# A change to a kernel

A Trainium2 kernel in Tile. Each change is traced through the code before it is run; then its result is given, and at the end why.

## The inputs

The reference program's inputs, by name, type and shape:

~~~text
L0_attn_x: float32 [8, 512, 256]
L0_attn_w_gate: float32 [256, 4]
L0_attn_w_q: float32 [256, 128]
L0_attn_w_k: float32 [4, 256, 128]
L0_attn_w_v: float32 [4, 256, 256]
L0_attn_w_gk1: float32 [4, 256, 16]
L0_attn_w_gk2: float32 [4, 16, 128]
L0_attn_b_gk: float32 [4, 128]
L0_attn_w_ks: float32 [256, 128]
L0_attn_w_vs: float32 [256, 256]
L0_attn_w_gk1s: float32 [256, 16]
L0_attn_w_gk2s: float32 [16, 128]
L0_attn_b_gks: float32 [128]
L0_attn_w_g: float32 [256, 256]
L0_attn_w_o: float32 [256, 256]
L0_attn_norm_w: float32 [64]
L0_ffn_Ws: float32 [256, 8]
L0_ffn_bs: float32 [8]
L0_ffn_W1: float32 [8, 256, 1024]
L0_ffn_b1: float32 [8, 1024]
L0_ffn_W2: float32 [8, 1024, 256]
L0_ffn_b2: float32 [8, 256]
~~~

## The kernel

This version passes the check below. Parts that the changes do not touch are left out, as marked.

~~~python
from contextlib import ExitStack
import concourse.bass as bass
import concourse.tile as tile
from concourse import mybir
from concourse._compat import with_exitstack
F32 = mybir.dt.float32
I32 = mybir.dt.int32
AF = mybir.ActivationFunctionType
ALU = mybir.AluOpType
AX = mybir.AxisListType
P = 128
B, S, D = 8, 512, 256
NC = S // P
HS = S // 2
NT = B * NC
N = B * S
H, HK, HV = 4, 32, 64
DK, DV = H * HK, H * HV
M = 4
NS = M + 1
LOW = 16
CAP = S // 2
MT = CAP // P
GATE_NORM = 16.0
EPS = 1e-5
LN_TINY = -87.33654
CH = 64
NCH = S // CH
REACH = 70.0
TALL = 750.0
WIDEST = D**0.5
BLOCKS = [P >> i for i in range(7)]
NL = len(BLOCKS)
KEEP_CH = NL * P // 2 + P
E, F = 8, 1024
K = N // E
NJ = K // P
NF = F // P
ROW = D + E
ONE_ROW = 96
ROUNDS = (7, 8)
# ... lines 42 to 55 stand in the diff
    ("i32", 32),
    ("token", NT),
    ("apart", S),
    ("spread64", P),
    ("tile_of", M * MT),
    ("of16", 16),
    ("first_row", M),
    ("flip", 3),
    ("enough", 3),
    ("ones_up", 3 * ROUNDS[0]),
# ... lines 66 to 71 stand in the diff
    _AT[_name] = (_W, _W + _n)
    _W += _n
def _constants():
    import numpy as np
    r = np.arange(P)
    s, t = r[:, None], r[None, :]
    c = {
        "ident": s == t,
        "cum": s <= t,
        "from_t": s >= t,
        "ones": np.ones((P, P)),
        "same": s // 16 == t // 16,
        "rows_before": (s // 16 == t // 16) & (s < t),
        "by32": s % 32 == t % 32,
        "quarter": np.arange(16)[None, :] // NJ == s // 32,
        "heads": (s // HK) == (np.arange(DV)[None, :] // HV),
        "head": (s // HK) == np.arange(H)[None, :],
        "lower": np.tile((np.arange(M)[None, :] < np.arange(M)[:, None]).reshape(1, -1), (P, 1)),
        "i16": np.tile(np.arange(16)[None, :], (P, 1)),
        "i32": np.tile(np.arange(32)[None, :], (P, 1)),
# ... lines 92 to 98 left out
    flip = np.array([1.0, 1.0, -1.0])
    c["flip"] = np.tile(flip, (P, 1))
    c["enough"] = np.tile([K - 0.5, K - 0.5, 2.0 * K - N - 1.0], (P, 1))
    for part, n, unit in zip(("up", "low"), ROUNDS, UNITS):
        steps = unit * 4.0 ** np.arange(n - 1, -1, -1)[:, None]
        c[f"ones_{part}"] = np.tile((steps * flip).reshape(-1), (P, 1))
        c[f"add_{part}"] = np.tile((steps * np.array([1.0, 2.0, -3.0]) + unit * np.array([0, 0, 0.5])).reshape(-1), (P, 1))
    pairs = []
# ... lines 107 to 113 left out
def kernel_body(
# ... lines 115 to 134 left out
    W1,
    b1,
    W2,
    b2,
    consts,
    pairs,
    out,
):
    nc = tc.nc
    PSUM = bass.MemoryType.PSUM
    out_rows = out.rearrange("b s d -> (b s) d")
    cpool = ctx.enter_context(tc.tile_pool(name="cpool", bufs=1))
    dpool = ctx.enter_context(tc.tile_pool(name="dpool", bufs=1, space=bass.MemoryType.DRAM))
    mm = ctx.enter_context(tc.tile_pool(name="mm", bufs=4, space=PSUM))
    acc = ctx.enter_context(tc.tile_pool(name="acc", bufs=2, space=PSUM))
    def bank(name):
# ... lines 151 to 160 stand in the diff
    ident, ones = C("ident"), C("ones")
    mhalf = cpool.tile([P, H * NC], F32, name="mhalf")
    nc.gpsimd.memset(mhalf, -0.5)
    rows = dpool.tile([N, ROW], F32, name="rows")
    rows_v = rows.rearrange("(n p) f -> p n f", p=P)
    prob = cpool.tile([P, 2, E, NT // 2], F32, name="prob")
# ... lines 167 to 173 left out
    def layernorm(pool, src, dst, name):
        st = pool.tile([P, NC, 6], F32, tag="ln_st", name=f"ln_st_{name}")
        mv = pool.tile([P, NC, 2], F32, tag="ln_mv", name=f"ln_mv_{name}")
        for c in range(NC):
            nc.vector.bn_stats(st[:, c, :], src[:, c, :])
# ... lines 179 to 184 left out
    def transposed(dst, src, name, bank=aux):
        for k in range(2):
            tp = bank(f"tp_{name}_{k}")
            for c in range(NC):
                nc.tensor.transpose(tp[:, c * P : (c + 1) * P], src[:, c, k * P : (k + 1) * P], ident)
            if k == 0:
                nc.vector.tensor_copy(dst[:, k, :], tp)
            else:
                nc.scalar.copy(dst[:, k, :], tp)
    wp = ctx.enter_context(tc.tile_pool(name="wp", bufs=1))
# ... lines 195 to 197 left out
    wq = wp.tile([P, 2, DK], F32, name="wq")
# ... lines 199 to 203 left out
    wk = wp.tile([P, 2, NS, DK], F32, name="wk")
    wv = wp.tile([P, 2, NS, DV], F32, name="wv")
    for m in (M, *range(M)):
        low, up2, bias = (w_gk1[m], w_gk2[m], b_gk[m]) if m < M else (w_gk1s, w_gk2s, b_gks)
        nc.scalar.dma_start(out=wgk1[:, :, m, :], in_=low.rearrange("(k p) r -> p k r", p=P))
        nc.scalar.dma_start(out=wgk2[:, m, :], in_=up2)
        nc.scalar.dma_start(out=bgk[:, m : m + 1], in_=bias.unsqueeze(1))
        nc.sync.dma_start(
            out=wk[:, :, m, :], in_=(w_k[m] if m < M else w_ks).rearrange("(k p) f -> p k f", p=P)
        )
        nc.sync.dma_start(
            out=wv[:, :, m, :], in_=(w_v[m] if m < M else w_vs).rearrange("(k p) f -> p k f", p=P)
        )
    wo = wp.tile([P, 2, D], F32, name="wo")
    nc.scalar.dma_start(out=wo, in_=w_o.rearrange("(k p) f -> p k f", p=P))
    nw = wp.tile([P, 1], F32, name="nw")
    for i in range(P // HV):
        nc.scalar.dma_start(out=nw[i * HV : (i + 1) * HV, :], in_=norm_w.unsqueeze(1))
    nc.vector.tensor_scalar(wo, wo, nw, None, ALU.mult)
    wsel = wp.tile([P, 2, E], F32, name="wsel")
# ... lines 224 to 229 stand in the diff
        return t
    def gate_and_logits(bp, sp, up, b, xnT):
        gate = bp.tile([P, NC, DV], F32, tag="gate", name=f"gate_{b}")
        lg = sp.tile([P, NC, M], F32, tag="lg", name=f"lg_{b}")
        for c in range(NC):
            gp = aux(f"gp_{b}_{c}")
            for k in range(2):
                nc.tensor.matmul(
                    gp[:, : DV + M],
# ... lines 239 to 243 left out
            nc.scalar.copy(gate[:, c, :], gp[:, :DV])
            nc.vector.tensor_copy(lg[:, c, :], gp[:, DV : DV + M])
        for i in range(2):
            ls = up.tile([P, NC // 2 * DV], F32, tag="sq", name=f"ls_{b}_{i}")
# ... lines 248 to 255 left out
    def routing(sp, b, lg):
# ... lines 257 to 268 left out
        lower = C("lower").unsqueeze(1).to_broadcast([P, NC, M * M])
# ... lines 270 to 302 left out
    def head_norms(sp, up, b, halves):
        ms = sp.tile([P, NC, H], F32, tag="ms", name=f"ms_{b}")
        for i in range(NC // 2):
            sq = up.tile([P, 2, DV], F32, tag="sq", name=f"sq_{b}_{i}")
# ... lines 307 to 314 left out
    def projected_out(up, b, xt, halves, gate, ri):
        for i in range(NC // 2):
# ... lines 317 to 332 left out
            yp = aux(f"yp_{b}_{i}")
# ... lines 334 to 381 left out
    NG = 1 + M // 2
    far = cpool.tile([P, B * NG * NCH], F32, name="far")
    squares = cpool.tile([P, 2 * NS + 1], F32, name="squares")
    def attention_by_chunks():
        with ExitStack() as actx:
            wc = actx.enter_context(tc.tile_pool(name="wc", bufs=1))
            bp = actx.enter_context(tc.tile_pool(name="bp", bufs=2))
            sp = actx.enter_context(tc.tile_pool(name="sp", bufs=2))
            up = actx.enter_context(tc.tile_pool(name="up", bufs=2))
            xp = actx.enter_context(tc.tile_pool(name="xp", bufs=3))
            xs = {0: load_x(xp, 0)}
            at = [wc.tile([P, NCH // 2, H, CH], F32, name=f"at{i}") for i in range(2)]
            for t in at:
                nc.gpsimd.memset(t, 0.0)
            zero = wc.tile([1, D], F32, name="zero")
# ... lines 397 to 402 stand in the diff
                for k in range(2):
                    nc.tensor.transpose(tp[:LOW, k * P : (k + 1) * P], wgk1[:, k, m, :], ident)
                w1t = up.tile([LOW, 2 * P], F32, tag="w1t", name=f"w1t_{m}")
                nc.vector.tensor_copy(w1t, tp[:LOW, : 2 * P])
                fp_ = bank(f"wgkp_{m}")
                for k in range(2):
                    nc.tensor.matmul(
                        fp_[:, k * DK : (k + 1) * DK],
# ... lines 411 to 415 left out
                nc.vector.tensor_copy(wgk[:, :, m, :], fp_[:, : 2 * DK].rearrange("p (k f) -> p k f", k=2))
            def places(b, kept, rw, minus):
                pos = sp.tile([P, NC, M], I32, tag="pos", name=f"pos_{b}")
                nc.vector.tensor_scalar(pos, minus, -1.0, -1.0, ALU.mult, ALU.add)
                pa = sp.tile([P, NC, M], I32, tag="pa", name=f"pa_{b}")
# ... lines 421 to 423 left out
                i16 = C("i16").unsqueeze(1).to_broadcast([P, NC * M, 16])
                oa = sp.tile([P, NC, M * 16], F32, tag="oa", name=f"oa_{b}")
# ... lines 426 to 431 left out
                ob = sp.tile([P, NC, M * 16], F32, tag="ob", name=f"ob_{b}")
# ... lines 433 to 441 left out
                who = aux(f"whoc_{b}")
# ... lines 443 to 462 left out
                pick = sp.tile([P, M * MT, 16], F32, tag="pick", name=f"pick_{b}")
# ... lines 464 to 494 left out
            nc.vector.tensor_scalar(row_of, C("token")[:, :NC], 1.0, None, ALU.add)
# ... lines 496 to 536 left out
            class Group:
# ... lines 538 to 613 left out
                def scores(self):
# ... lines 615 to 618 left out
                    for h0 in range(0, H, 2):
                        sc = [bank(f"sc_{u}_{h}") for h in range(h0, h0 + 2)]
                        for c in range(NCH):
                            i, p = c % 2, c // 2
                            for r in range(2):
                                lo = c * CH + r * CH // 2
                                for h in range(h0, h0 + 2):
                                    hs = slice(h * HK, (h + 1) * HK)
                                    js = slice(i * CH + r * CH // 2, i * CH + (r + 1) * CH // 2)
                                    queries = qa[hs, c * CH : (c + 1) * CH].rearrange("p (r t) -> p r t", r=2)
                                    if r == 1:
                                        queries = queries[:, 1:2, :].to_broadcast([HK, 2, CH // 2])
                                    nc.tensor.matmul(
                                        sc[h - h0][js, p * CH : (p + 1) * CH].rearrange("p (r t) -> p r t", r=2),
                                        lhsT=ka[hs, lo : lo + CH // 2],
                                        rhs=queries,
                                        start=True,
                                        stop=True,
                                    )
# ... lines 638 to 644 stand in the diff
                    for n in range(NC):
                        nc.tensor.transpose(tp[:, n * P : (n + 1) * P], ka[:, n * P : (n + 1) * P], ident)
                    self.kn = kn = up.tile([P, S], F32, tag="kn", name=f"kn_{u}")
                    nc.scalar.copy(kn, tp)
                def outputs(self):
                    u, runs, kn, vals, wm, wh, a, qa = self.u, self.runs, self.kn, self.vals, self.wm, self.wh, self.a, self.qa
                    b, gi = self.b, self.gi
                    kv = [bank(f"kv_{u}_{i}") for i in range(2)]
                    for run in runs:
                        for c in run[:-1]:
                            i, p = c % 2, c // 2
                            for h in range(H):
                                hs = slice(h * HK, (h + 1) * HK)
                                nc.tensor.matmul(
                                    kv[i][hs, p * HV : (p + 1) * HV],
                                    lhsT=kn[i * CH : (i + 1) * CH, p * P + h * HK : p * P + (h + 1) * HK],
                                    rhs=vals[i * CH : (i + 1) * CH, p, h * HV : (h + 1) * HV],
# ... lines 662 to 665 left out
                    st = up.tile([P, NCH - 1, H, HV], F32, tag="st", name=f"st_{u}")
# ... lines 667 to 684 left out
                    for h in range(H):
                        for c in range(NCH):
                            i, p = c % 2, c // 2
                            js = slice(i * CH, (i + 1) * CH)
                            nc.tensor.matmul(
# ... lines 690 to 694 left out
                                skip_group_check=True,
                            )
                    for run in runs:
                        for c in run[1:]:
                            i, p = c % 2, c // 2
                            nc.tensor.matmul(
                                op[p // 2][i * CH : (i + 1) * CH, p % 2, :],
                                lhsT=qa[:, c * CH : (c + 1) * CH],
                                rhs=st[:, c - 1].rearrange("p h v -> p (h v)"),
                                start=False,
                                stop=True,
                                skip_group_check=True,
                            )
                    og = bp.tile([P, NC, DV], F32, tag="o_s" if gi == 0 else "o_m", name=f"o_{u}")
                    for i in range(NC // 2):
                        nc.scalar.copy(og[:, 2 * i : 2 * i + 2, :], op[i])
                    if gi == 0:
                        state[b]["o"] = og
                    else:
# ... lines 714 to 719 stand in the diff
            routed(0)
            groups[0].decays()
            groups[0].keys_and_queries()
            for g in groups:
                nxt = groups[g.i + 1] if g.i + 1 < len(groups) else None
                if nxt:
                    nxt.decays()
                g.scores()
# ... lines 728 to 733 stand in the diff
                        normed(later)
                    if prev >= 0:
                        combined(prev)
# ... lines 737 to 742 left out
                elif prev >= 0:
                    expert_inputs(bp, sp, prev, state[prev]["x"])
            q = state[B - 1]
# ... lines 746 to 761 stand in the diff
            bp = actx.enter_context(tc.tile_pool(name="bpb", bufs=2))
            sp = actx.enter_context(tc.tile_pool(name="spb", bufs=2))
            up = actx.enter_context(tc.tile_pool(name="upb", bufs=1))
            xp = actx.enter_context(tc.tile_pool(name="xpb", bufs=3))
            xs = {0: load_x(xp, 0)}
            wgk2b = wb_.tile([ONE_ROW + 1, NS, DK], F32, name="wgk2b")
            nc.gpsimd.memset(wgk2b, 0.0)
            for m in range(NS):
# ... lines 770 to 775 stand in the diff
            low_t = [wb_.tile([ONE_ROW + 1, S], F32, name=f"low_t{i}") for i in range(2)]
            for t in at + qbd + low_t:
                nc.gpsimd.memset(t, 0.0)
# ... lines 779 to 781 left out
            for b in range(B):
                if b + 1 < B:
                    xs[b + 1] = load_x(xp, b + 1)
                xt = xs.pop(b)
                xn = bp.tile([P, NC, D], F32, tag="xn", name=f"xnb_{b}")
# ... lines 787 to 790 left out
                kept, rw, _ = routing(sp, b, lg)
# ... lines 792 to 827 left out
                for m in range(NS):
# ... lines 829 to 841 left out
                    nc.scalar.activation(lz, lz, AF.Ln, bias=1.0)
                    g = up.tile([P, NC, DK], F32, tag="g", name=f"g_{u}")
                    gf = g.rearrange("p c f -> p (c f)")
                    nc.vector.scalar_tensor_tensor(gf, zp, 0.0, lz, ALU.min, ALU.subtract)
                    if m < M:
                        nc.gpsimd.tensor_tensor(g, g, kept16[:, :, m : m + 1].to_broadcast([P, NC, DK]), ALU.mult)
                    else:
# ... lines 849 to 855 stand in the diff
                        nc.scalar.copy(d[:, NL, :], gc[:, i * HS : (i + 1) * HS])
                        for l, size in enumerate(BLOCKS):
                            cum = d[:, NL, :].rearrange("p (n t) -> p n t", t=size)
                            rel = d[:, l, :].rearrange("p (n t) -> p n t", t=size)
                            mid = cum[:, :, size // 2 - 1 : size // 2].to_broadcast([P, HS // size, size // 2])
                            nc.vector.tensor_tensor(rel[:, :, : size // 2], mid, cum[:, :, : size // 2], ALU.subtract)
                            nc.vector.tensor_tensor(rel[:, :, size // 2 :], cum[:, :, size // 2 :], mid, ALU.subtract)
                        cum = d[:, NL, :].rearrange("p (n t) -> p n t", t=P)
                        nc.vector.tensor_tensor(
                            d[:, NL + 1, :].rearrange("p (n t) -> p n t", t=P),
                            cum[:, :, P - 1 : P].to_broadcast([P, HS // P, P]),
                            cum,
                            ALU.subtract,
# ... lines 869 to 871 left out
                    kp = bank(f"kp_{u}")
# ... lines 873 to 899 left out
                    qb = qbd[(b * NS + m) % n_q]
                    for h in range(H):
                        hs = slice(h * HK, (h + 1) * HK)
# ... lines 903 to 906 left out
                    tp = bank(f"ktp_{u}")
                    for c in range(NC - 1):
                        nc.tensor.transpose(tp[:, c * P : (c + 1) * P], kt[:, c * P : (c + 1) * P], ident)
# ... lines 910 to 912 left out
                    for c in range(NC - 1):
                        if c % 2 == 0:
                            kv = bank(f"kv_{u}_{c}")
# ... lines 916 to 922 stand in the diff
                        state.append(st)
                    for c in range(NC):
                        cs = slice(c * P, (c + 1) * P)
                        rel = dec[c // 2][:, :NL, (c % 2) * P : (c % 2 + 1) * P]
                        kd = up.tile([P, NL, P], F32, tag="kd", name=f"kd_{u}_{c}")
                        nc.gpsimd.tensor_tensor(kd, keys[:, cs].unsqueeze(1).to_broadcast([P, NL, P]), rel, ALU.mult)
                        qd = up.tile([P, NL, H, P // 2], F32, tag="qd", name=f"qd_{u}_{c}")
                        for l, size in enumerate(BLOCKS):
# ... lines 931 to 933 left out
                            eng.tensor_tensor(
                                qd[:, l].rearrange("p h (n t) -> p h n t", t=half),
                                qb[:, :, cs].rearrange("p h (n t) -> p h n t", t=size)[:, :, :, half:],
                                second.unsqueeze(1).to_broadcast([P, H, n, half]),
# ... lines 938 to 941 left out
                        for l, size in enumerate(BLOCKS):
                            n, half = P // size, size // 2
                            if l % 2 == 0:
                                ap = bank(f"ap_{u}_{c}_{l}")
# ... lines 946 to 949 left out
                                rhs=qd[:, l].rearrange("p h t -> p (h t)"),
                                start=True,
                                stop=True,
# ... lines 953 to 959 stand in the diff
                                sc.rearrange("p (h n t) -> p h n t", h=H, t=half),
                            )
                        sc = ap[:, 256 : 256 + H]
# ... lines 963 to 969 stand in the diff
                        for h in range(H):
                            nc.tensor.matmul(
                                o[:, h * HV : (h + 1) * HV],
# ... lines 973 to 975 left out
                                stop=(m == NS - 1 and c == 0 and h == H - 1),
                                skip_group_check=True,
                            )
                        if c > 0:
                            nc.tensor.matmul(
                                o,
                                lhsT=qt[:, c * P : (c + 1) * P],
                                rhs=state[c],
                                start=False,
                                stop=(m == NS - 1),
# ... lines 986 to 1201 stand in the diff
    "L0_attn_w_q",
    "L0_attn_w_k",
    "L0_attn_w_v",
    "L0_attn_w_gk1",
# ... lines 1206 to 1223 left out
def kernel(**inputs):
# ... lines 1225 to 1229 left out
    consts, pairs = _constants()
# ... lines 1231 to 1244 left out
~~~

## The check

Each version is built for the chip and then run in the instruction-level simulator with its race detector on. The run must end, and the outputs must be finite and agree with the reference within bounds. A version can fail by a data race, a semaphore race, a deadlock, NaN or inf, wrong values, a read of memory that it has not written, or a refusal by the build. The simulator fills memory that was never written with NaN and refuses most reads of bytes that still belong to an earlier tile. Tile gives a tile its slot at its first write; tiles of one tag take their slots in the order in which the code first writes them, while other ready work may be reordered; a deadlock over slots is found when the kernel is built.

## Change 1, to the kernel above

~~~diff
--- before.py
+++ after.py
@@ -42,14 +42,12 @@
 UNITS = (1.0, 2.0**-16)
 _WIDTHS = [
     ("ident", P),
-    ("cum", P),
     ("from_t", P),
     ("ones", P),
     ("same", P),
     ("rows_before", P),
     ("by32", P),
     ("quarter", 16),
-    ("heads", DV),
     ("head", H),
     ("lower", M * M),
     ("i16", 16),
@@ -66,6 +64,8 @@
     ("ones_low", 3 * ROUNDS[1]),
     ("add_up", 3 * ROUNDS[0]),
     ("add_low", 3 * ROUNDS[1]),
+    ("cum", P),
+    ("heads", DV),
 ]
 _AT, _W = {}, 0
 for _name, _n in _WIDTHS:
@@ -151,10 +151,11 @@
         return mm.tile([P, 512], F32, tag="mm", name=name)
     def aux(name):
         return mm.tile([P, 512], F32, tag="aux", bufs=2, name=name)
-    cst = cpool.tile([P, _W], F32, name="cst")
-    nc.sync.dma_start(out=cst, in_=consts)
-    keep = cpool.tile([P, KEEP_CH + CH], I32, name="keep")
-    nc.scalar.dma_start(out=keep, in_=pairs)
+    n_first = _AT["cum"][0]
+    cst = cpool.tile([P, n_first], F32, name="cst")
+    nc.sync.dma_start(out=cst, in_=consts[:, :n_first])
+    keep = cpool.tile([P, CH], I32, name="keep")
+    nc.scalar.dma_start(out=keep, in_=pairs[:, KEEP_CH:])
     def C(name):
         lo, hi = _AT[name]
         return cst[:, lo:hi]
@@ -224,6 +225,9 @@
     nc.scalar.dma_start(out=wsel, in_=Ws.rearrange("(k p) e -> p k e", p=P))
     bsel = wp.tile([P, E], F32, name="bsel")
     nc.scalar.dma_start(out=bsel, in_=bs.partition_broadcast(P))
+    b1r = wp.tile([E * NF, P], F32, name="b1r")
+    nc.scalar.dma_start(out=b1r, in_=b1.rearrange("e (k p) -> (e k) p", p=P))
+    b1s = cpool.tile([P, E * NF], F32, name="b1s")
     def load_x(pool, b):
         t = pool.tile([P, NC, D], F32, tag="x", name=f"x_{b}")
         nc.sync.dma_start(out=t, in_=x[b].rearrange("(c p) d -> p c d", p=P))
@@ -397,6 +401,9 @@
             nc.gpsimd.memset(zero, 0.0)
             nbgk = wc.tile([P, NS], F32, name="nbgk")
             nc.vector.tensor_scalar(nbgk, bgk, -1.0, None, ALU.mult)
+            b1p = bank("b1p")
+            nc.tensor.transpose(b1p[:, : E * NF], b1r, ident[: E * NF, : E * NF])
+            nc.vector.tensor_copy(b1s, b1p[:, : E * NF])
             wgk = wc.tile([P, 2, NS, DK], F32, name="wgk")
             for m in (M, *range(M)):
                 tp = bank(f"w1t_{m}")
@@ -638,7 +645,7 @@
                         for h in range(h0, h0 + 2):
                             nc.vector.copy_predicated(
                                 a[:, :, h, :],
-                                keep[:, KEEP_CH:].unsqueeze(1).to_broadcast([P, NCH // 2, CH]),
+                                keep.unsqueeze(1).to_broadcast([P, NCH // 2, CH]),
                                 sc[h - h0][:, : NCH // 2 * CH].rearrange("p (n t) -> p n t", t=CH),
                             )
                     tp = bank(f"ktp_{u}")
@@ -714,6 +721,17 @@
                         nc.sync.dma_start(
                             out=state[b]["yrows"][1 + (gi - 1) * S : 1 + gi * S, :].rearrange("(n p) f -> p n f", p=P), in_=og
                         )
+            def weight_squares():
+                for m in range(NS):
+                    for i, w in enumerate((wk[:, :, m, :], wv[:, :, m, :])):
+                        sq = up.tile([P, 2 * DV], F32, tag="sq", name=f"wsq_{m}_{i}")
+                        n = DV * (i + 1)
+                        sqv = sq[:, :n].rearrange("p (k f) -> p k f", k=2)
+                        nc.scalar.activation(sqv, w, AF.Square, accum_out=squares[:, 2 * m + i : 2 * m + i + 1])
+                sq = up.tile([P, 2 * DV], F32, tag="sq", name="wsq_q")
+                nc.scalar.activation(
+                    sq[:, : 2 * DK].rearrange("p (k f) -> p k f", k=2), wq, AF.Square, accum_out=squares[:, 2 * NS :]
+                )
             n_used = 0
             groups = [Group(i) for i in range(B * NG)]
             normed(0)
@@ -728,6 +746,8 @@
                 if nxt:
                     nxt.keys_and_queries()
                 g.outputs()
+                if g.i == NG:
+                    weight_squares()
                 prev, later = g.b - 1, g.b + 1
                 if g.gi == 0:
                     if later < B:
@@ -746,16 +766,6 @@
             combined(B - 1)
             projected_out(up, B - 1, q["x"], q["halves"], q["gate"], q["ri"])
             expert_inputs(bp, sp, B - 1, q["x"])
-            for m in range(NS):
-                for i, w in enumerate((wk[:, :, m, :], wv[:, :, m, :])):
-                    sq = up.tile([P, 2 * DV], F32, tag="sq", name=f"wsq_{m}_{i}")
-                    n = DV * (i + 1)
-                    sqv = sq[:, :n].rearrange("p (k f) -> p k f", k=2)
-                    nc.scalar.activation(sqv, w, AF.Square, accum_out=squares[:, 2 * m + i : 2 * m + i + 1])
-            sq = up.tile([P, 2 * DV], F32, tag="sq", name="wsq_q")
-            nc.scalar.activation(
-                sq[:, : 2 * DK].rearrange("p (k f) -> p k f", k=2), wq, AF.Square, accum_out=squares[:, 2 * NS :]
-            )
     def attention_by_blocks():
         with ExitStack() as actx:
             wb_ = actx.enter_context(tc.tile_pool(name="wb", bufs=1))
@@ -770,6 +780,11 @@
                 up2, bias = (w_gk2[m], b_gk[m : m + 1, :]) if m < M else (w_gk2s, b_gks.unsqueeze(0))
                 nc.scalar.dma_start(out=wgk2b[m * LOW : (m + 1) * LOW, m, :], in_=up2)
                 nc.scalar.dma_start(out=wgk2b[ONE_ROW : ONE_ROW + 1, m, :], in_=bias)
+            more = wb_.tile([P, P + DV], F32, name="more")
+            nc.sync.dma_start(out=more, in_=consts[:, n_first:])
+            cum_c, heads_c = more[:, :P], more[:, P:]
+            keep_b = wb_.tile([P, KEEP_CH], I32, name="keep_b")
+            nc.scalar.dma_start(out=keep_b, in_=pairs[:, :KEEP_CH])
             n_at, n_q = 3, 2
             at = [wb_.tile([P, H, P], F32, name=f"atb{i}") for i in range(n_at)]
             qbd = [wb_.tile([P, H, S], F32, name=f"qbd{i}") for i in range(n_q)]
@@ -849,7 +864,7 @@
                         nc.gpsimd.tensor_scalar(gf, gf, 1.0 / GATE_NORM, None, ALU.mult)
                     gc = bank(f"gc_{u}")
                     for c in range(NC):
-                        nc.tensor.matmul(gc[:, c * P : (c + 1) * P], lhsT=g[:, c, :], rhs=C("cum"), start=True, stop=True)
+                        nc.tensor.matmul(gc[:, c * P : (c + 1) * P], lhsT=g[:, c, :], rhs=cum_c, start=True, stop=True)
                     dec = []
                     for i in range(2):
                         d = up.tile([P, NL + 2, HS], F32, tag="dec", bufs=2, name=f"dec_{u}_{i}")
@@ -916,7 +931,7 @@
                         add = kv[:, (c % 2) * DV : (c % 2 + 1) * DV]
                         nc.tensor.matmul(add, lhsT=kn[:, c * P : (c + 1) * P], rhs=vals[c][:, m, :], start=True, stop=True)
                         st = up.tile([P, DV], F32, tag=f"st{c}", name=f"st_{u}_{c}")
-                        nc.vector.tensor_tensor(st, add, C("heads"), ALU.mult)
+                        nc.vector.tensor_tensor(st, add, heads_c, ALU.mult)
                         if c > 0:
                             end = dec[c // 2][:, NL, (c % 2 + 1) * P - 1 : (c % 2 + 1) * P]
                             nc.vector.scalar_tensor_tensor(st, state[c], end, st, ALU.mult, ALU.add)
@@ -953,7 +968,7 @@
                             )
                             nc.vector.copy_predicated(
                                 a.rearrange("p h (n t) -> p h n t", t=size)[:, :, :, half:],
-                                keep[:, l * P // 2 : (l + 1) * P // 2]
+                                keep_b[:, l * P // 2 : (l + 1) * P // 2]
                                 .rearrange("p (n t) -> p n t", t=half)
                                 .unsqueeze(1)
                                 .to_broadcast([P, H, n, half]),
@@ -963,7 +978,7 @@
                         nc.tensor.matmul(sc, lhsT=qk[:, c * P : (c + 1) * P], rhs=C("head"), start=True, stop=True)
                         nc.vector.copy_predicated(
                             a,
-                            keep[:, NL * P // 2 : KEEP_CH].unsqueeze(1).to_broadcast([P, H, P]),
+                            keep_b[:, NL * P // 2 : KEEP_CH].unsqueeze(1).to_broadcast([P, H, P]),
                             sc.unsqueeze(2).to_broadcast([P, H, P]),
                         )
                         o = op[c // 2][:, c % 2, :]
@@ -986,216 +1001,221 @@
                                 skip_group_check=True,
                             )
                 finish(bp, sp, up, b, xt, op, gate)
+    def experts(way, beside=None):
+        with ExitStack() as ectx:
+            tk = ectx.enter_context(tc.tile_pool(name=f"tk{way}", bufs=1))
+            lw = ectx.enter_context(tc.tile_pool(name=f"lw{way}", bufs=3))
+            fp = ectx.enter_context(tc.tile_pool(name=f"fp{way}", bufs=2))
+            yo = ectx.enter_context(tc.tile_pool(name=f"yo{way}", bufs=4))
+            def load_expert(e):
+                w1 = lw.tile([P, 2, F], F32, tag="w1", name=f"w1_{e}{way}")
+                nc.sync.dma_start(out=w1, in_=W1[e].rearrange("(k p) f -> p k f", p=P))
+                w2 = lw.tile([P, NF, D], F32, tag="w2", name=f"w2_{e}{way}")
+                nc.sync.dma_start(out=w2, in_=W2[e].rearrange("(k p) d -> p k d", p=P))
+                return w1, w2
+            weights = {e: load_expert(e) for e in range(2)}
+            b2s = tk.tile([P, E, D], F32, name=f"b2s{way}")
+            nc.sync.dma_start(out=b2s, in_=b2.partition_broadcast(P))
+            pt = bank(f"pt{way}")
+            for i in range(2):
+                nc.tensor.transpose(pt[:, i * P : (i + 1) * P], prob[:, i].rearrange("p e n -> p (e n)"), ident)
+            bits = tk.tile([P, 2 * P], I32, name=f"bits{way}")
+            nc.vector.tensor_copy(bits.bitcast(F32), pt[:, : 2 * P])
+            half_bits = tk.tile([P, 2, 2 * P], I32, name=f"half_bits{way}")
+            nc.vector.tensor_scalar(half_bits[:, 0], bits, 16, None, ALU.arith_shift_right)
+            nc.vector.tensor_scalar(half_bits[:, 1], bits, 0xFFFF, None, ALU.bitwise_and)
+            upper = tk.tile([P, 2 * P], F32, name=f"upper{way}")
+            nc.vector.tensor_copy(upper, half_bits[:, 0])
+            lower = tk.tile([P, 2 * P], F32, name=f"lower{way}")
+            nc.vector.tensor_scalar(lower, half_bits[:, 1], UNITS[1], None, ALU.mult)
+            def kth_largest(v, part, n):
+                t = fp.tile([P, 1], F32, tag="t", name=f"t_{part}{way}")
+                nc.vector.memset(t, 0.0)
+                cand = C(f"add_{part}")[:, 0:3]
+                for i in range(n):
+                    step = UNITS[part == "low"] * 4.0 ** (n - 1 - i)
+                    u = f"{part}_{i}"
+                    seen = fp.tile([P, 2, 2 * P], F32, tag="seen", name=f"seen_{u}{way}")
+                    count = fp.tile([P, 3], F32, tag="count", name=f"count_{u}{way}")
+                    nc.scalar.activation(seen[:, 1], v, AF.Sign, bias=cand[:, 2:3], accum_out=count[:, 2:3])
+                    for j in range(2):
+                        nc.vector.tensor_scalar(
+                            seen[:, 0], v, cand[:, j : j + 1], None, ALU.is_ge, ALU.add, accum_out=count[:, j : j + 1]
+                        )
+                    if i + 1 < n:
+                        base = fp.tile([P, 3], F32, tag="base", name=f"base_{u}{way}")
+                        nc.vector.scalar_tensor_tensor(
+                            base, C("flip"), t, C(f"add_{part}")[:, 3 * (i + 1) : 3 * (i + 2)], ALU.mult, ALU.add
+                        )
+                    total = bank(f"total_{u}{way}")
+                    nc.tensor.matmul(total[:, :3], lhsT=C("same"), rhs=count, start=True, stop=True)
+                    ok = fp.tile([P, 3], F32, tag="ok", name=f"ok_{u}{way}")
+                    digit = fp.tile([P, 1], F32, tag="digit", name=f"digit_{u}{way}")
+                    nc.vector.scalar_tensor_tensor(
+                        ok, total[:, :3], 1.0, C("enough"), ALU.mult, ALU.is_ge, accum_out=digit
+                    )
+                    if i + 1 < n:
+                        cand = fp.tile([P, 3], F32, tag="cand", name=f"cand_{u}{way}")
+                        nc.vector.scalar_tensor_tensor(
+                            cand, C(f"ones_{part}")[:, 3 * i : 3 * (i + 1)], digit, base, ALU.mult, ALU.add
+                        )
+                    nt = fp.tile([P, 1], F32, tag="t", name=f"t_{u}{way}")
+                    nc.vector.scalar_tensor_tensor(nt, digit, step, t, ALU.mult, ALU.add)
+                    t = nt
+                return t
+            top = kth_largest(upper, "up", ROUNDS[0])
+            nc.vector.scalar_tensor_tensor(lower, upper, top, lower, ALU.subtract, ALU.add)
+            low = kth_largest(lower, "low", ROUNDS[1])
+            taken = tk.tile([P, 2 * P], F32, name=f"taken{way}")
+            rhs_a = tk.tile([P, 2], F32, name=f"rhs_a{way}")
+            nc.vector.tensor_scalar(taken, lower, low, None, ALU.is_gt, ALU.add, accum_out=rhs_a[:, 0:1])
+            equal = tk.tile([P, 2 * P], F32, name=f"equal{way}")
+            nc.vector.tensor_scalar(equal, lower, low, None, ALU.is_equal)
+            nth = tk.tile([P, 2 * P], F32, name=f"nth{way}")
+            one = ones[:, 0:1].to_broadcast([P, 2 * P])
+            for i in range(2):
+                ts = slice(i * P, (i + 1) * P)
+                nc.vector.tensor_tensor_scan(nth[:, ts], one[:, ts], equal[:, ts], 0.0, ALU.mult, ALU.add)
+            nc.vector.tensor_tensor(rhs_a[:, 1:2], rhs_a[:, 0:1], nth[:, P - 1 : P], ALU.add)
+            rhs_b = tk.tile([P, 2], F32, name=f"rhs_b{way}")
+            nc.vector.tensor_copy(rhs_b, nth.rearrange("p (i t) -> p i t", i=2)[:, :, P - 1])
+            room = bank(f"room{way}")
+            nc.tensor.matmul(room[:, :2], lhsT=C("same"), rhs=rhs_a, start=True, stop=False)
+            nc.tensor.matmul(room[:, :2], lhsT=C("rows_before"), rhs=rhs_b, start=False, stop=True)
+            limit = tk.tile([P, 2], F32, name=f"limit{way}")
+            nc.vector.tensor_scalar(limit, room[:, :2], -1.0, float(K), ALU.mult, ALU.add)
+            for i in range(2):
+                ts = slice(i * P, (i + 1) * P)
+                nc.vector.scalar_tensor_tensor(equal[:, ts], nth[:, ts], limit[:, i : i + 1], equal[:, ts], ALU.is_le, ALU.mult)
+            nc.vector.tensor_tensor(taken, taken, equal, ALU.add)
+            nc.vector.tensor_tensor_scan(nth, one, taken, 0.0, ALU.mult, ALU.add)
+            first = bank(f"first{way}")
+            nc.tensor.matmul(first[:, :1], lhsT=C("rows_before"), rhs=nth[:, 2 * P - 1 :], start=True, stop=True)
+            first_s = tk.tile([P, 1], F32, name=f"first_s{way}")
+            nc.vector.tensor_copy(first_s, first[:, :1])
+            nc.vector.scalar_tensor_tensor(nth, nth, first_s, taken, ALU.add, ALU.mult)
+            by_token = bank(f"by_token{way}")
+            for i in range(2):
+                nc.tensor.transpose(by_token[:, i * P : (i + 1) * P], nth[:, i * P : (i + 1) * P], ident)
+            place = tk.tile([P, 2, E, NT // 2], I32, name=f"place{way}")
+            nc.vector.tensor_scalar(place.rearrange("p i e n -> p (i e n)"), by_token[:, : 2 * P], -1.0, None, ALU.add)
+            place_a = tk.tile([P, 2, E, NT // 2], I32, name=f"place_a{way}")
+            nc.vector.tensor_scalar(place_a, place, 5, None, ALU.arith_shift_right)
+            place_b = tk.tile([P, 2, E, NT // 2], I32, name=f"place_b{way}")
+            nc.vector.tensor_scalar(place_b, place, 31, None, ALU.bitwise_and)
+            idx = tk.tile([P, E * NJ], I32, name=f"idx{way}")
+            def find_tokens(e):
+                oa = fp.tile([P, NT, 16], F32, tag="oa", name=f"oa_{e}{way}")
+                ob = fp.tile([P, NT, 32], F32, tag="ob", name=f"ob_{e}{way}")
+                h = NT // 2
+                for i in range(2):
+                    nc.vector.tensor_tensor(
+                        oa[:, i * h : (i + 1) * h],
+                        place_a[:, i, e].unsqueeze(2).to_broadcast([P, h, 16]),
+                        C("i16").unsqueeze(1).to_broadcast([P, h, 16]),
+                        ALU.is_equal,
+                    )
+                    nc.vector.tensor_tensor(
+                        ob[:, i * h : (i + 1) * h],
+                        place_b[:, i, e].unsqueeze(2).to_broadcast([P, h, 32]),
+                        C("i32").unsqueeze(1).to_broadcast([P, h, 32]),
+                        ALU.is_equal,
+                    )
+                nc.vector.tensor_tensor(oa, oa, C("token").unsqueeze(2).to_broadcast([P, NT, 16]), ALU.mult)
+                who = bank(f"who_{e}{way}")
+                for n in range(NT):
+                    j = n % 4
+                    nc.tensor.matmul(
+                        who[j * 32 : (j + 1) * 32, :16],
+                        lhsT=ob[:, n, :],
+                        rhs=oa[:, n, :],
+                        start=(n < 4),
+                        stop=(n >= NT - 4),
+                        skip_group_check=True,
+                    )
+                whos = fp.tile([P, 16], F32, tag="whos", name=f"whos_{e}{way}")
+                nc.vector.tensor_copy(whos, who[:, :16])
+                sprd = bank(f"sprd_{e}{way}")
+                nc.tensor.matmul(sprd[:, :16], lhsT=C("by32"), rhs=whos, start=True, stop=True)
+                pick = fp.tile([P, 16], F32, tag="pick", name=f"pick_{e}{way}")
+                nc.vector.tensor_tensor(pick, sprd[:, :16], C("quarter"), ALU.mult)
+                idx_f = fp.tile([P, NJ], F32, tag="idx_f", name=f"idx_f_{e}{way}")
+                nc.vector.tensor_reduce(idx_f, pick.rearrange("p (u i) -> p i u", u=4), AX.X, ALU.add)
+                nc.vector.tensor_copy(idx[:, e * NJ : (e + 1) * NJ], idx_f)
+            def gather(e):
+                xg = fp.tile([P, NJ, ROW], F32, tag="xg", name=f"xg_{e}{way}")
+                for j in range(NJ):
+                    i = e * NJ + j
+                    nc.gpsimd.indirect_dma_start(
+                        out=xg[:, j, :],
+                        out_offset=None,
+                        in_=rows,
+                        in_offset=bass.IndirectOffsetOnAxis(ap=idx[:, i : i + 1], axis=0),
+                    )
+                return xg
+            xgs = {}
+            for e in range(3):
+                find_tokens(e)
+                if e < 2:
+                    xgs[e] = gather(e)
+            for e in range(E):
+                if e + 2 < E:
+                    weights[e + 2] = load_expert(e + 2)
+                if e + 3 < E:
+                    find_tokens(e + 3)
+                if e > 0 and e + 1 < E:
+                    xgs[e + 1] = gather(e + 1)
+                if e == E // 2 and beside:
+                    beside()
+                w1, w2 = weights.pop(e)
+                xg = xgs.pop(e)
+                xgT = fp.tile([P, 2, K], F32, tag="xgT", name=f"xgT_{e}{way}")
+                transposed(xgT, xg, f"e{e}{way}")
+                hT = fp.tile([P, NF, K], F32, tag="hT", name=f"hT_{e}{way}")
+                for f in range(NF):
+                    hp = bank(f"hp_{e}_{f}{way}")
+                    for k in range(2):
+                        nc.tensor.matmul(
+                            hp, lhsT=w1[:, k, f * P : (f + 1) * P], rhs=xgT[:, k, :], start=(k == 0), stop=(k == 1)
+                        )
+                    nc.scalar.activation(hT[:, f, :], hp, AF.Gelu_apprx_tanh, bias=b1s[:, e * NF + f : e * NF + f + 1])
+                for j in range(NJ):
+                    yp = aux(f"eyp_{e}_{j}{way}")
+                    for f in range(NF):
+                        nc.tensor.matmul(
+                            yp[:, :D],
+                            lhsT=hT[:, f, j * P : (j + 1) * P],
+                            rhs=w2[:, f, :],
+                            start=(f == 0),
+                            stop=(f == NF - 1),
+                        )
+                    y = yo.tile([P, D], F32, tag="y", name=f"y_{e}_{j}{way}")
+                    nc.vector.tensor_tensor(y, yp[:, :D], b2s[:, e, :], ALU.add)
+                    nc.vector.tensor_scalar(y, y, xg[:, j, D + e : D + e + 1], None, ALU.mult)
+                    i = e * NJ + j
+                    nc.gpsimd.indirect_dma_start(
+                        out=out_rows,
+                        out_offset=bass.IndirectOffsetOnAxis(ap=idx[:, i : i + 1], axis=0),
+                        in_=y,
+                        in_offset=None,
+                        compute_op=ALU.add,
+                    )
+    bad = cpool.tile([P, 2], F32, name="bad")
+    bad_i = cpool.tile([P, 1], I32, name="bad_i")
+    def first_way_failed():
+        nc.vector.tensor_reduce(bad[:, 0:1], far, AX.X, ALU.max)
+        nc.vector.tensor_scalar(bad[:, 0:1], bad[:, 0:1], REACH * GATE_NORM, None, ALU.is_gt)
+        nc.vector.tensor_reduce(bad[:, 1:2], squares, AX.X, ALU.add)
+        n_bad = bank("n_bad")
+        nc.tensor.matmul(n_bad[:, :2], lhsT=ones, rhs=bad, start=True, stop=True)
+        nc.vector.tensor_scalar(bad[:, 1:2], n_bad[:, 1:2], (TALL / WIDEST) ** 2, None, ALU.is_gt)
+        nc.vector.tensor_tensor(bad_i, n_bad[:, 0:1], bad[:, 1:2], ALU.add)
     attention_by_chunks()
-    bad = cpool.tile([P, 2], F32, name="bad")
-    nc.vector.tensor_reduce(bad[:, 0:1], far, AX.X, ALU.max)
-    nc.vector.tensor_scalar(bad[:, 0:1], bad[:, 0:1], REACH * GATE_NORM, None, ALU.is_gt)
-    nc.vector.tensor_reduce(bad[:, 1:2], squares, AX.X, ALU.add)
-    n_bad = bank("n_bad")
-    nc.tensor.matmul(n_bad[:, :2], lhsT=ones, rhs=bad, start=True, stop=True)
-    nc.vector.tensor_scalar(bad[:, 1:2], n_bad[:, 1:2], (TALL / WIDEST) ** 2, None, ALU.is_gt)
-    bad_i = cpool.tile([P, 1], I32, name="bad_i")
-    nc.vector.tensor_tensor(bad_i, n_bad[:, 0:1], bad[:, 1:2], ALU.add)
+    experts("", first_way_failed)
     n = nc.values_load(bad_i[0:1, 0:1], min_val=0, max_val=P + 1)
     with tc.If(n > 0):
         attention_by_blocks()
-    tk = ctx.enter_context(tc.tile_pool(name="tk", bufs=1))
-    lw = ctx.enter_context(tc.tile_pool(name="lw", bufs=3))
-    fp = ctx.enter_context(tc.tile_pool(name="fp", bufs=2))
-    yo = ctx.enter_context(tc.tile_pool(name="yo", bufs=4))
-    def load_expert(e):
-        w1 = lw.tile([P, 2, F], F32, tag="w1", name=f"w1_{e}")
-        nc.sync.dma_start(out=w1, in_=W1[e].rearrange("(k p) f -> p k f", p=P))
-        w2 = lw.tile([P, NF, D], F32, tag="w2", name=f"w2_{e}")
-        nc.sync.dma_start(out=w2, in_=W2[e].rearrange("(k p) d -> p k d", p=P))
-        return w1, w2
-    weights = {e: load_expert(e) for e in range(2)}
-    b1s = tk.tile([P, E, NF], F32, name="b1s")
-    nc.scalar.dma_start(out=b1s, in_=b1.rearrange("e (k p) -> p e k", p=P))
-    b2s = tk.tile([P, E, D], F32, name="b2s")
-    nc.scalar.dma_start(out=b2s, in_=b2.partition_broadcast(P))
-    pt = bank("pt")
-    for i in range(2):
-        nc.tensor.transpose(pt[:, i * P : (i + 1) * P], prob[:, i].rearrange("p e n -> p (e n)"), ident)
-    bits = tk.tile([P, 2 * P], I32, name="bits")
-    nc.vector.tensor_copy(bits.bitcast(F32), pt[:, : 2 * P])
-    half_bits = tk.tile([P, 2, 2 * P], I32, name="half_bits")
-    nc.vector.tensor_scalar(half_bits[:, 0], bits, 16, None, ALU.arith_shift_right)
-    nc.vector.tensor_scalar(half_bits[:, 1], bits, 0xFFFF, None, ALU.bitwise_and)
-    upper = tk.tile([P, 2 * P], F32, name="upper")
-    nc.vector.tensor_copy(upper, half_bits[:, 0])
-    lower = tk.tile([P, 2 * P], F32, name="lower")
-    nc.vector.tensor_scalar(lower, half_bits[:, 1], UNITS[1], None, ALU.mult)
-    def kth_largest(v, part, n):
-        t = fp.tile([P, 1], F32, tag="t", name=f"t_{part}")
-        nc.vector.memset(t, 0.0)
-        cand = C(f"add_{part}")[:, 0:3]
-        for i in range(n):
-            step = UNITS[part == "low"] * 4.0 ** (n - 1 - i)
-            u = f"{part}_{i}"
-            seen = fp.tile([P, 2, 2 * P], F32, tag="seen", name=f"seen_{u}")
-            count = fp.tile([P, 3], F32, tag="count", name=f"count_{u}")
-            nc.scalar.activation(seen[:, 1], v, AF.Sign, bias=cand[:, 2:3], accum_out=count[:, 2:3])
-            for j in range(2):
-                nc.vector.tensor_scalar(
-                    seen[:, 0], v, cand[:, j : j + 1], None, ALU.is_ge, ALU.add, accum_out=count[:, j : j + 1]
-                )
-            if i + 1 < n:
-                base = fp.tile([P, 3], F32, tag="base", name=f"base_{u}")
-                nc.vector.scalar_tensor_tensor(
-                    base, C("flip"), t, C(f"add_{part}")[:, 3 * (i + 1) : 3 * (i + 2)], ALU.mult, ALU.add
-                )
-            total = bank(f"total_{u}")
-            nc.tensor.matmul(total[:, :3], lhsT=C("same"), rhs=count, start=True, stop=True)
-            ok = fp.tile([P, 3], F32, tag="ok", name=f"ok_{u}")
-            digit = fp.tile([P, 1], F32, tag="digit", name=f"digit_{u}")
-            nc.vector.scalar_tensor_tensor(
-                ok, total[:, :3], 1.0, C("enough"), ALU.mult, ALU.is_ge, accum_out=digit
-            )
-            if i + 1 < n:
-                cand = fp.tile([P, 3], F32, tag="cand", name=f"cand_{u}")
-                nc.vector.scalar_tensor_tensor(
-                    cand, C(f"ones_{part}")[:, 3 * i : 3 * (i + 1)], digit, base, ALU.mult, ALU.add
-                )
-            nt = fp.tile([P, 1], F32, tag="t", name=f"t_{u}")
-            nc.vector.scalar_tensor_tensor(nt, digit, step, t, ALU.mult, ALU.add)
-            t = nt
-        return t
-    top = kth_largest(upper, "up", ROUNDS[0])
-    nc.vector.scalar_tensor_tensor(lower, upper, top, lower, ALU.subtract, ALU.add)
-    low = kth_largest(lower, "low", ROUNDS[1])
-    taken = tk.tile([P, 2 * P], F32, name="taken")
-    rhs_a = tk.tile([P, 2], F32, name="rhs_a")
-    nc.vector.tensor_scalar(taken, lower, low, None, ALU.is_gt, ALU.add, accum_out=rhs_a[:, 0:1])
-    equal = tk.tile([P, 2 * P], F32, name="equal")
-    nc.vector.tensor_scalar(equal, lower, low, None, ALU.is_equal)
-    nth = tk.tile([P, 2 * P], F32, name="nth")
-    one = ones[:, 0:1].to_broadcast([P, 2 * P])
-    for i in range(2):
-        ts = slice(i * P, (i + 1) * P)
-        nc.vector.tensor_tensor_scan(nth[:, ts], one[:, ts], equal[:, ts], 0.0, ALU.mult, ALU.add)
-    nc.vector.tensor_tensor(rhs_a[:, 1:2], rhs_a[:, 0:1], nth[:, P - 1 : P], ALU.add)
-    rhs_b = tk.tile([P, 2], F32, name="rhs_b")
-    nc.vector.tensor_copy(rhs_b, nth.rearrange("p (i t) -> p i t", i=2)[:, :, P - 1])
-    room = bank("room")
-    nc.tensor.matmul(room[:, :2], lhsT=C("same"), rhs=rhs_a, start=True, stop=False)
-    nc.tensor.matmul(room[:, :2], lhsT=C("rows_before"), rhs=rhs_b, start=False, stop=True)
-    limit = tk.tile([P, 2], F32, name="limit")
-    nc.vector.tensor_scalar(limit, room[:, :2], -1.0, float(K), ALU.mult, ALU.add)
-    for i in range(2):
-        ts = slice(i * P, (i + 1) * P)
-        nc.vector.scalar_tensor_tensor(equal[:, ts], nth[:, ts], limit[:, i : i + 1], equal[:, ts], ALU.is_le, ALU.mult)
-    nc.vector.tensor_tensor(taken, taken, equal, ALU.add)
-    nc.vector.tensor_tensor_scan(nth, one, taken, 0.0, ALU.mult, ALU.add)
-    first = bank("first")
-    nc.tensor.matmul(first[:, :1], lhsT=C("rows_before"), rhs=nth[:, 2 * P - 1 :], start=True, stop=True)
-    first_s = tk.tile([P, 1], F32, name="first_s")
-    nc.vector.tensor_copy(first_s, first[:, :1])
-    nc.vector.scalar_tensor_tensor(nth, nth, first_s, taken, ALU.add, ALU.mult)
-    by_token = bank("by_token")
-    for i in range(2):
-        nc.tensor.transpose(by_token[:, i * P : (i + 1) * P], nth[:, i * P : (i + 1) * P], ident)
-    place = tk.tile([P, 2, E, NT // 2], I32, name="place")
-    nc.vector.tensor_scalar(place.rearrange("p i e n -> p (i e n)"), by_token[:, : 2 * P], -1.0, None, ALU.add)
-    place_a = tk.tile([P, 2, E, NT // 2], I32, name="place_a")
-    nc.vector.tensor_scalar(place_a, place, 5, None, ALU.arith_shift_right)
-    place_b = tk.tile([P, 2, E, NT // 2], I32, name="place_b")
-    nc.vector.tensor_scalar(place_b, place, 31, None, ALU.bitwise_and)
-    idx = tk.tile([P, E * NJ], I32, name="idx")
-    def find_tokens(e):
-        oa = fp.tile([P, NT, 16], F32, tag="oa", name=f"oa_{e}")
-        ob = fp.tile([P, NT, 32], F32, tag="ob", name=f"ob_{e}")
-        h = NT // 2
-        for i in range(2):
-            nc.vector.tensor_tensor(
-                oa[:, i * h : (i + 1) * h],
-                place_a[:, i, e].unsqueeze(2).to_broadcast([P, h, 16]),
-                C("i16").unsqueeze(1).to_broadcast([P, h, 16]),
-                ALU.is_equal,
-            )
-            nc.vector.tensor_tensor(
-                ob[:, i * h : (i + 1) * h],
-                place_b[:, i, e].unsqueeze(2).to_broadcast([P, h, 32]),
-                C("i32").unsqueeze(1).to_broadcast([P, h, 32]),
-                ALU.is_equal,
-            )
-        nc.vector.tensor_tensor(oa, oa, C("token").unsqueeze(2).to_broadcast([P, NT, 16]), ALU.mult)
-        who = bank(f"who_{e}")
-        for n in range(NT):
-            j = n % 4
-            nc.tensor.matmul(
-                who[j * 32 : (j + 1) * 32, :16],
-                lhsT=ob[:, n, :],
-                rhs=oa[:, n, :],
-                start=(n < 4),
-                stop=(n >= NT - 4),
-                skip_group_check=True,
-            )
-        whos = fp.tile([P, 16], F32, tag="whos", name=f"whos_{e}")
-        nc.vector.tensor_copy(whos, who[:, :16])
-        sprd = bank(f"sprd_{e}")
-        nc.tensor.matmul(sprd[:, :16], lhsT=C("by32"), rhs=whos, start=True, stop=True)
-        pick = fp.tile([P, 16], F32, tag="pick", name=f"pick_{e}")
-        nc.vector.tensor_tensor(pick, sprd[:, :16], C("quarter"), ALU.mult)
-        idx_f = fp.tile([P, NJ], F32, tag="idx_f", name=f"idx_f_{e}")
-        nc.vector.tensor_reduce(idx_f, pick.rearrange("p (u i) -> p i u", u=4), AX.X, ALU.add)
-        nc.vector.tensor_copy(idx[:, e * NJ : (e + 1) * NJ], idx_f)
-    def gather(e):
-        xg = fp.tile([P, NJ, ROW], F32, tag="xg", name=f"xg_{e}")
-        for j in range(NJ):
-            i = e * NJ + j
-            nc.gpsimd.indirect_dma_start(
-                out=xg[:, j, :],
-                out_offset=None,
-                in_=rows,
-                in_offset=bass.IndirectOffsetOnAxis(ap=idx[:, i : i + 1], axis=0),
-            )
-        return xg
-    xgs = {}
-    for e in range(3):
-        find_tokens(e)
-        if e < 2:
-            xgs[e] = gather(e)
-    for e in range(E):
-        if e + 2 < E:
-            weights[e + 2] = load_expert(e + 2)
-        if e + 3 < E:
-            find_tokens(e + 3)
-        if e > 0 and e + 1 < E:
-            xgs[e + 1] = gather(e + 1)
-        w1, w2 = weights.pop(e)
-        xg = xgs.pop(e)
-        xgT = fp.tile([P, 2, K], F32, tag="xgT", name=f"xgT_{e}")
-        transposed(xgT, xg, f"e{e}")
-        hT = fp.tile([P, NF, K], F32, tag="hT", name=f"hT_{e}")
-        for f in range(NF):
-            hp = bank(f"hp_{e}_{f}")
-            for k in range(2):
-                nc.tensor.matmul(
-                    hp, lhsT=w1[:, k, f * P : (f + 1) * P], rhs=xgT[:, k, :], start=(k == 0), stop=(k == 1)
-                )
-            nc.scalar.activation(hT[:, f, :], hp, AF.Gelu_apprx_tanh, bias=b1s[:, e, f : f + 1])
-        for j in range(NJ):
-            yp = aux(f"eyp_{e}_{j}")
-            for f in range(NF):
-                nc.tensor.matmul(
-                    yp[:, :D],
-                    lhsT=hT[:, f, j * P : (j + 1) * P],
-                    rhs=w2[:, f, :],
-                    start=(f == 0),
-                    stop=(f == NF - 1),
-                )
-            y = yo.tile([P, D], F32, tag="y", name=f"y_{e}_{j}")
-            nc.vector.tensor_tensor(y, yp[:, :D], b2s[:, e, :], ALU.add)
-            nc.vector.tensor_scalar(y, y, xg[:, j, D + e : D + e + 1], None, ALU.mult)
-            i = e * NJ + j
-            nc.gpsimd.indirect_dma_start(
-                out=out_rows,
-                out_offset=bass.IndirectOffsetOnAxis(ap=idx[:, i : i + 1], axis=0),
-                in_=y,
-                in_offset=None,
-                compute_op=ALU.add,
-            )
+        experts("_2")
 _INS = [
     "L0_attn_x",
     "L0_attn_w_gate",
~~~

### Trace

1. Hunks in order.
   - `_WIDTHS`: "cum" and "heads" move to the end.
   - `cst` is cut to `n_first` columns, and `keep` to `CH` columns loaded from `pairs[:, KEEP_CH:]`.
   - New `b1r` [64, 128] in `wp`; new `b1s` [128, 64] in `cpool`.
   - New bank `b1p` (tag "mm"), transposed and copied into `b1s`.
   - `copy_predicated` reads `keep` whole.
   - The `squares` writes move into `weight_squares()`, called at `g.i == NG`, using tag "sq".
   - Blocks path: new `more` and `keep_b`, read in place of `C("cum")`, `C("heads")` and `keep`.
   - The expert code becomes `experts(way, beside)` with its own pools. The failure test moves to a callback. The second expert run is inside the `If`.

2. Constants. `_AT` is filled in `_WIDTHS` order, so "cum" now starts at `n_first` and "heads" follows it. The widths are P = 128 and DV = 256, 384 columns in all. `more` is [128, P + DV] = [128, 384], and `consts[:, n_first:]` has the same 384. `more[:, :P]` is cum and `more[:, P:]` is heads. Would a remaining `C("cum")` or `C("heads")` index past `cst`? The printed uses are the gate matmul and the state multiply, and both are replaced. Lines 538 to 613 and some others are left out, so a further use cannot be seen and is not assumed.

3. Masks. KEEP_CH = 7 * 64 + 128 = 576. The chunk mask was `keep[:, 576:640]` and is now a 64-column tile filled from `pairs[:, 576:]`. Its broadcast shape stays [128, 4, 64]. In the blocks, l = 0 reads columns 0:64, l = 3 reads 192:256, l = 6 reads 384:448, and the diagonal reads 448:576. `keep_b` holds exactly 0:576. Both remain I32, and their DMAs precede the reads through the tile dependencies.

4. Bias layout. `b1.rearrange("e (k p) -> (e k) p")` gives 8 * 8 = 64 rows of 128, matching `b1r` [64, 128]. The transpose takes 64 partitions and 128 columns with the identity `ident[:64, :64]`, and writes `b1p[:, :64]` over 128 partitions. That is fp32 into 256 bytes of one bank. Column e * 8 + f at partition p is b1[e, f*128 + p]. First read: e = 0, f = 0 uses column 0. A middle read, e = 4, f = 3, uses 35. The last, e = 7, f = 7, uses 63. Each is a [P, 1] fp32 bias in SBUF. Who writes it before the second expert run? `b1s` is in `cpool` with its own storage and is never overwritten, so the write in the chunk path serves both.

5. Is the temporary bank a slot trap? The "mm" tag has four slots. `b1p` is written by one transpose and released after its Vector copy, which waits only for `b1r`, `ident` and the transpose. It does not depend on any later bank, so no cycle forms. PSUM still uses the same pools and tags.

6. `weight_squares`. NG = 1 + 4 // 2 = 3, and groups run 0 to 23, so the call happens once, at g.i = 3. m = 0 writes columns 0 and 1, m = 2 writes 4 and 5, m = 4 writes 8 and 9, and wq writes column 10. `squares` has 2 * 5 + 1 = 11 columns, so all are filled. The scratch is 512 columns; k uses 2 * 128 and v uses 2 * 256. The neighbouring "sq" tiles are also 512 columns. Each new scratch tile is written and released by its one activation, so the two slots rotate without holding one another.

7. The test callback. `bad` and `bad_i` exist before `experts` is called. At e == E // 2 = 4, `beside` runs once, and it reads `far` and `squares`, both from the completed chunk trace. Vector writes column 0, tests it, and reduces into column 1. The ones matmul takes [128, 2] into `n_bad`, and Vector then writes `bad_i`. Is `values_load` able to read it early? It is traced after the whole of `experts("")`, and Tile carries the read dependency on `bad_i`. The matmul reads `bad` before column 1 is replaced, and that anti-dependency is tracked too.

8. Expert rotation. Weights 0 and 1 are loaded first; e = 0 adds 2, e = 3 adds 5, e = 5 adds 7. `lw` has three buffers, and the oldest weights are used in the same trip. `xg` has two: 0 and 1 before the loop, then e = 1 gathers 2 after trip 0 is traced, and e = 6 gathers 7. The added callback takes no `fp`, `lw` or `yo` slot. Closed.

9. Output order. Could the first expert additions remain in `out` when the blocks path runs? On that path `finish` handles every batch again, and its projection writes the rows before `experts("_2")` adds. The projection's store itself is left out. Before the change the same two attention paths both wrote `out` with the experts after them, so the blocks path had to replace rather than add. The new order is chunk store, additions, blocks store, additions. The Trainium skill's DMA page says that one queue does not order two DMAs and that the completion semaphore does; `out`, `rows` and `prob` are accessed through tracked tensors, so Tile supplies those waits across the `If`.

10. What if the chunk path has overflowed when its experts run? Could a bad probability make a gather index leave 0..4095? Selection views the fp32 bits as integers, so the thresholds are finite even for a NaN pattern. `find_tokens` builds one-hots from `place` and sums the matching token. Running places are unique, and a place above 511 has a high part of 16 or more and matches none of the `i16` columns. A missing place gives a sum of 0. Indices therefore stay in range, and the polluted output is replaced as in step 9.

11. Space. The chunk path loses 384 + 576 = 960 columns, 3840 bytes, and gains `b1s` 256 and `b1r` 512. The blocks path takes the 3840 back in `more` and `keep_b`, a net growth of 768 bytes. The expert pools gain nothing comparable: `b1s` moved, and `cst` and `keep` shrank. The pools close at each `ExitStack` end, so the blocks do not sit above the first expert pools. The full blocks sum cannot be formed because its tile list is partly left out.

12. Names and operands. Pools and tiles carry `way`, so the second run does not reuse a name. `b2s` moves to the SP queue with the same shape and no cast. No GpSimd operand is in PSUM among the new lines. The indirect DMAs stay on GpSimd, and their accumulation is allowed there.

13. Weighing. No printed line gives a certain fault. The riskiest new access is the speculative expert accumulation into `out` ahead of a possible blocks rewrite; the tracked dependencies and the full rewrite through `finish` close it. Small remaining risks are a hidden use of a moved constant and the 768 bytes in the blocks path. The forecast is a pass.

Verdict before the run: it passes the check (chance of passing: 82 in 100).

### Result

The version passed the check. It also gave the right result on a Trainium2 chip.

## Why change 1 passed

A near version was refused by the build:

~~~text
AssertionError: matmul output free dimension mismatch: expected 256 (rhs free dimension), but got 128
  line 1262, in kernel: kernel_body(tc, *args)
  line 1217, in kernel_body: attention_by_blocks()
  line 867, in attention_by_blocks: nc.tensor.matmul(gc[:, c * P : (c + 1) * P], lhsT=g[:, c, :], rhs=cum, start=True, stop=True)
~~~

From that version to this one:

~~~diff
--- before.py
+++ after.py
@@ -783,5 +783,5 @@
             more = wb_.tile([P, P + DV], F32, name="more")
             nc.sync.dma_start(out=more, in_=consts[:, n_first:])
-            cum, heads = more[:, :P], more[:, P:]
+            cum_c, heads_c = more[:, :P], more[:, P:]
             keep_b = wb_.tile([P, KEEP_CH], I32, name="keep_b")
             nc.scalar.dma_start(out=keep_b, in_=pairs[:, :KEEP_CH])
@@ -865,5 +865,5 @@
                     gc = bank(f"gc_{u}")
                     for c in range(NC):
-                        nc.tensor.matmul(gc[:, c * P : (c + 1) * P], lhsT=g[:, c, :], rhs=cum, start=True, stop=True)
+                        nc.tensor.matmul(gc[:, c * P : (c + 1) * P], lhsT=g[:, c, :], rhs=cum_c, start=True, stop=True)
                     dec = []
                     for i in range(2):
@@ -932,5 +932,5 @@
                         nc.tensor.matmul(add, lhsT=kn[:, c * P : (c + 1) * P], rhs=vals[c][:, m, :], start=True, stop=True)
                         st = up.tile([P, DV], F32, tag=f"st{c}", name=f"st_{u}_{c}")
-                        nc.vector.tensor_tensor(st, add, heads, ALU.mult)
+                        nc.vector.tensor_tensor(st, add, heads_c, ALU.mult)
                         if c > 0:
                             end = dec[c // 2][:, NL, (c % 2 + 1) * P - 1 : (c % 2 + 1) * P]
~~~

The place where the change could most easily break is the name given to the moved constant. Inside `attention_by_blocks`, the decay loop binds `cum = d[:, NL, :].rearrange(...)` for each block size and again after it with t=P. The gate matmul in the loop over m sits above those bindings and runs again on the next m.

In the near version `more[:, :P]` was itself called `cum`. On m = 0 the matmul read the 128-column constant. From m = 1 it would read the last rebinding, a view of `d[:, NL, :]`, HS = 256 elements per partition. The output slice `gc[:, c * P : (c + 1) * P]` has 128. The message says exactly this: "expected 256 (rhs free dimension), but got 128", at the line with `rhs=cum`.

This version binds `cum_c, heads_c = more[:, :P], more[:, P:]` and reads `rhs=cum_c`, which no printed line rebinds. The kernel before the change was protected by `C("cum")`, a fresh lookup in `cst` at each use. The rule comes from Python scoping in the code and from the message's shape check. `heads` was renamed too; no message shows a fault in it.

The trace in hindsight. The forecast was right, but no step tested the deciding risk. Step 2 found "`more[:, :P]` is cum" and checked width, offset and the remaining `C("cum")` and `C("heads")` uses, never the local `cum` bound later in the same loop. Step 13 named the `out` accumulation as riskiest; the near run shows the name was a real one.

Steps 9 and 11 rested partly on left-out lines (the body of `finish`, the tile list of the blocks path). The pass settles that the build found space and that no moved constant was looked up past `cst`. Whether the run took the `If` branch is not shown.

To carry over. When a lookup such as `C("cum")` is replaced by a local variable read inside a loop, search the whole function for another binding of that name, and run the loop to its second trip.
